# A change to a kernel

A Trainium2 kernel in raw Bass. Each change is traced through the code before it is run; then its result is given, and at the end why.

## The inputs

From the reference program:

~~~python
kernel_name = 'mk_hybrid_d1_jaxref_r8_20dd0f'
~~~

The reference program's inputs, by name, type and shape:

~~~text
L0_attn_a_x: float32 [16, 256, 128]
L0_attn_a_Wq: float32 [128, 128]
L0_attn_a_bq: float32 [128]
L0_attn_a_Wk: float32 [128, 128]
L0_attn_a_bk: float32 [128]
L0_attn_a_Wv: float32 [128, 128]
L0_attn_a_bv: float32 [128]
L0_attn_a_Wo: float32 [128, 128]
L0_attn_a_bo: float32 [128]
L0_attn_b_c_attn_w: float32 [128, 384]
L0_attn_b_c_attn_b: float32 [384]
L0_attn_b_c_proj_w: float32 [128, 128]
L0_attn_b_c_proj_b: float32 [128]
L0_ffn_gate_w: float32 [64, 128]
L0_ffn_gate_bias: float32 [64]
L0_ffn_Wg: float32 [64, 88, 128]
L0_ffn_Wu: float32 [64, 88, 128]
L0_ffn_Wd: float32 [64, 128, 88]
L0_ffn_Sg: float32 [176, 128]
L0_ffn_Su: float32 [176, 128]
L0_ffn_Sd: float32 [128, 176]
~~~

## The kernel

This version passes the check below. Parts that the changes do not touch are left out, as marked.

~~~python
from contextlib import ExitStack
import numpy as np
import concourse.bass as bass
from concourse import mybir
F32 = mybir.dt.float32
F32R = mybir.dt.float32r
F16 = mybir.dt.float16
BF16 = mybir.dt.bfloat16
I32 = mybir.dt.int32
ACT = mybir.ActivationFunctionType
ALU = mybir.AluOpType
AX = mybir.AxisListType
P = 128
D = 128
BATCH, SEQ = 16, 256
TOKENS = BATCH * SEQ
TILE = 512
NTILES = TOKENS // TILE
NSUB = TILE // P
HEADS, HD = 16, 8
QUADS = HEADS // 4
EXPERTS, INNER = 64, 88
GROUPS, GSIZE, TOP_GROUPS = 8, 8, 4
ROUTED = EXPERTS * INNER
SHARED = 2 * INNER
SHARED_UNITS = 2
LN_EPS = 1e-5
FLOW_EPS = 1e-6
NEG = -1.0e30
SCALE = 1.0 / float(np.sqrt(HD))
NSUBS = TOKENS // P
PAIRS = NSUBS // 2
U32 = mybir.dt.uint32
RUN = 4
TAIL = 2 * P
HALF = P // 2
SLOTS = 5
LOCAL = 304
LOCAL_PAD = 320
TILE_RUNS = 32
MTILES = 368
MGROUPS = MTILES // 4
DUMP = MTILES * TILE_RUNS
RUN_ROWS = DUMP + PAIRS * P
SENT_ROWS = NSUBS * LOCAL_PAD
SHIFT = 12288.0
CHUNKS = 3
UNITS = SHARED_UNITS * NTILES
EARLY = 8
UNIT = 8
XS, WS, HS, TS = 64.0, 16.0, 16.0, 64.0
GUW = 4 * INNER
YS = 16.0
ROUND = 12582912.0
FAR = 1024
# ... lines 56 to 58 left out
    def then(ins):
        steps[0] += 1
        ins.then_inc(made, 1)
        pool.wait_ge(made, steps[0])
    def quadrant(t, a, b):
        return t[a * EXPERTS:(a + 1) * EXPERTS, b * EXPERTS:(b + 1) * EXPERTS]
# ... lines 65 to 106 left out
def rows_of(g, parity, k, r):
    return g.qk_dram[parity, k].rearrange("h (i r d) t -> r (h i) d t", r=4, d=HD)[r]
def store_fixed(g, sp):
    sp.wait_ge(g.cleared, 2)
    for k in range(2):
        for u in range(2):
            sp.dma_start(rows_of(g, u, k, 3), g.fixed[:, k, :]).then_inc(g.fixed_stored, 16)
    sp.wait_ge(g.fixed_stored, 64)
def store_parts(g, sp, n):
    for k in range(2):
        sp.wait_ge(g.split, 2 * n + k + 1)
        for r in range(3):
            sp.dma_start(rows_of(g, n % 2, k, r), g.parts[:, k, r, :]).then_inc(g.qk_stored[n % 2], 16)
def load_stacked(g, sp, b):
    n, c = divmod(b, 2)
    sp.wait_ge(g.qk_stored[n % 2], 96 * (n // 2 + 1))
    for k, dst in enumerate((g.q_st, g.k_st)):
        src = g.qk_dram[n % 2, k].rearrange("h p t -> p h t")
        sp.dma_start(dst[:, b % 4, :, :], src[:, :, c * SEQ:(c + 1) * SEQ]).then_inc(g.qk_loaded[b % 4], 16)
KEYS = 64.0
AREA = 3 * P
def layernorm(nc, g, tag, logits, ins=None, masks=False):
    with ExitStack() as ctx:
        def sb(n, s, d=F32): return ctx.enter_context(nc.sbuf_tensor(f"{tag}_{n}", s, d))
# ... lines 131 to 135 left out
        C, V = len(centre), len(var)
# ... lines 137 to 142 left out
        if first:
# ... lines 144 to 148 left out
            LOADS = 6 + 2 * QUADS * 4
# ... lines 150 to 154 left out
            def _(sp):
                pairs = [(stacked[0][:], ins["wq_b"]), (stacked[1][:], ins["wk_b"]), (wv[:], ins["wv_b"]), (g.wo_b[:], ins["wo_b"]),
                         (g.bo_b[:], ins["bo_b"]), (bv[:], ins["bv_b"].rearrange("o d -> d o"))]
                for h in range(QUADS):
                    for i in range(4):
                        at = h * 32 + i * HD
                        for k, name in enumerate(("bq_b", "bk_b")):
                            pairs.append((g.bqk[at:at + HD, k:k + 1], ins[name][32 * i:32 * i + HD, h:h + 1]))
                for dst, src in pairs:
                    sp.dma_start(dst, src, allow_slow_non_contiguous=True).then_inc(loaded, 16)
                sp.wait_ge(loaded, 16 * LOADS)
        if masks:
            @block.sync
            def _(sp):
                store_fixed(g, sp)
                store_parts(g, sp, 0)
                load_stacked(g, sp, 0)
                load_stacked(g, sp, 1)
# ... lines 173 to 211 left out
        def _(act):
            act.preload_act_table_set("natural_log_exp_and_others")
            if first:
                act.activation(w16[:, 0, :], g.wqkv_a[:], ACT.Copy, scale=WS).then_inc(flow_hi, 1)
            for n in range(NTILES + 2):
                if n < NTILES:
# ... lines 218 to 236 left out
                if first and n == 3:
                    act.activation(g.bias_hi[:], g.bias[:], ACT.Copy)
                    act.activation(bias16[:], g.bias[:], ACT.Copy).then_inc(flow_bias, 1)
                if first and n == 6:
                    act.wait_ge(loaded, 16 * LOADS)
                    for k in range(2):
                        act.activation(g.w16[:, 0, k, :].rearrange("p (h i d) -> p h i d", h=QUADS, d=HD), heads[k], ACT.Copy, scale=WS)
                    act.activation(g.w16[:, 0, 2, :], wv[:], ACT.Copy, scale=WS).then_inc(weights_hi, 1)
            if logits:
                act.preload_act_table_set("sigmoid_and_others")
# ... lines 247 to 289 left out
            def then(ins):
                steps[0] += 1
                ins.then_inc(made, 1)
                pool.wait_ge(made, steps[0])
# ... lines 294 to 305 left out
def routing(nc, g, tag):
    with ExitStack() as ctx:
        def sb(n, s, d=F32): return ctx.enter_context(nc.sbuf_tensor(f"{tag}_{n}", s, d))
        sem = g.sems(tag)
        N = NSUBS * EXPERTS
        FIRST, SECOND = slice(0, N // 2), slice(N // 2, N)
# ... lines 312 to 314 left out
        NG = NSUBS * GROUPS
# ... lines 316 to 339 left out
        def _(act):
# ... lines 341 to 343 left out
            def turned_rows(k):
                act.wait_ge(turned, k + 1)
                act.activation(g.xw[:, 4 * k:4 * k + 4, :].rearrange("p b c -> p (b c)"), g.bank[k % 2].bitcast(F16),
                               ACT.Copy).then_inc(copied, 1)
            def taken(u):
                act.wait_ge(gate_up, u + 1)
                if u >= 3:
                    act.wait_ge(down_done, u - 2)
                act.activation(silu[u % 3][:], ps_gate[u % 2][0:INNER, :], ACT.Silu, scale=1.0 / (XS * WS)).then_inc(silu_done, 1)
                if u >= 3:
                    act.wait_ge(h_ready, u - 2)
                act.activation(up[u % 3][:], ps_up[u % 2][0:INNER, :], ACT.Copy, scale=1.0 / (XS * WS)).then_inc(up_copied, 1)
            def placed(half):
                act.wait_ge(ranked, half + 1)
                act.wait_ge(start_ready, 1)
                for k in range(PAIRS // 2):
                    q = half * PAIRS // 2 + k
                    act.activation(g.place[:, q, :], ps_rank[:, k, :], ACT.Identity, bias=start4[:, q:q + 1]).then_inc(place_ready, 1)
            for u in range(UNITS):
                if u < 8:
                    turned_rows(u)
# ... lines 365 to 368 left out
        def _(pool):
            for u in range(UNITS):
                pool.wait_ge(silu_done, u + 1)
                pool.wait_ge(up_copied, u + 1)
                pool.tensor_tensor(silu[u % 3][:], silu[u % 3][:], up[u % 3][:], ALU.mult).then_inc(h_ready, 1)
# ... lines 374 to 376 left out
            def link(ins):
                steps[0] += 1
                ins.then_inc(chain, 1)
                dve.wait_ge(chain, steps[0])
            def add(v):
                dve.wait_ge(down_done, SHARED_UNITS * (v + 1))
                x = g.x_res[:, v * TILE:(v + 1) * TILE]
                dve.tensor_tensor(x, ps_down[v % 2], x, ALU.add).then_inc(added, 1)
# ... lines 385 to 471 left out
        def _(pe):
            def turn(k):
                if k >= 2:
                    pe.wait_ge(copied, k - 1)
                out = g.bank[k % 2].bitcast(F16)
                for b in range(4):
                    at = slice((4 * k + b) * P, (4 * k + b + 1) * P)
                    pe.transpose(out[:, 2 * b * P:(2 * b + 1) * P], g.xh[:, at], g.ident16[:])
                    m = pe.transpose(out[:, (2 * b + 1) * P:(2 * b + 2) * P], g.xl[:, at], g.ident16[:])
                m.then_inc(turned, 1)
# ... lines 482 to 494 left out
            def down(u):
                c = u % SHARED_UNITS
                pe.wait_ge(h_ready, u + 1)
                v = u // SHARED_UNITS
                if c == 0 and v >= 2:
                    pe.wait_ge(added, v - 1)
                pe.matmul(ps_down[v % 2], g.sd[:, c, :], silu[u % 3][:], start=(c == 0), stop=(c == SHARED_UNITS - 1)).then_inc(down_done, 1)
            def count(half):
                pe.wait_ge(picked_ready, half + 1)
                for k in range(PAIRS // 2):
                    q = half * PAIRS // 2 + k
                    m = pe.matmul(ps_count[:, q:q + 1], picked[:, q * P:(q + 1) * P], g.ones16[:, 0:1], start=True, stop=True)
                return m
            def rank(half):
                if half:
                    pe.wait_ge(place_ready, PAIRS // 2)
                else:
                    pe.wait_ge(start_ready, 1)
                for k in range(PAIRS // 2):
                    q = half * PAIRS // 2 + k
                    m = pe.matmul(ps_rank[:, k, :], picked[:, q * P:(q + 1) * P], g.tri16[:], start=True, stop=True)
                m.then_inc(ranked, 1)
            for u in range(UNITS):
                if u < 8:
                    turn(u)
# ... lines 520 to 530 left out
            rank(0)
            down(UNITS - 2)
            down(UNITS - 1)
            rank(1)
def dispatch(nc, g, tag):
    with ExitStack() as ctx:
        def sb(n, s, d=F32): return ctx.enter_context(nc.sbuf_tensor(f"{tag}_{n}", s, d))
        sem = g.sems(tag)
        N = NSUBS * EXPERTS
        scores, picked, runs, before, ends = g.scores, g.picked, g.runs, g.before, g.ends
# ... lines 541 to 547 left out
        both, first, used = (summed[:, k, :] for k in range(3))
# ... lines 549 to 561 left out
        (offsets_ready, pick_ready, rows_ready, sent_act, padded, chain, tiles_ready,
         owner_ready, parts_ready, passed_ready, table_parts, table_copied, seen_ready,
         latest_made, latest_ready, origin_ready, masked, total_ready, weighed, hi_ready, lo_ready, wT_ready, wT_copied,
         spot_ready, looked, compared, product_ready, sent_dve, bounds_ready) = (
             sem(n) for n in ("offsets_ready", "pick_ready", "rows_ready", "sent_act", "padded", "chain",
                              "tiles_ready", "owner_ready", "parts_ready", "passed_ready",
                              "table_parts", "table_copied", "seen_ready",
                              "latest_made", "latest_ready", "origin_ready", "masked", "total_ready", "weighed", "hi_ready",
                              "lo_ready", "wT_ready", "wT_copied", "spot_ready", "looked", "compared", "product_ready", "sent_dve", "bounds_ready"))
        written = [sem(f"written{k}") for k in range(SLOTS)]
# ... lines 572 to 585 left out
        K = SLOTS * PAIRS
# ... lines 587 to 608 left out
            def offsets(b):
                half = slice((b % 2) * EXPERTS, (b % 2 + 1) * EXPERTS)
                if b >= 2 * EARLY:
                    pe.wait_ge(owner_ready, b // 2 - EARLY + 1)
                pe.matmul(ps_z[b % 2], g.place[half, b // 2, :], g.owner[half, b // 2, 0:LOCAL], start=True, stop=False)
                pe.matmul(ps_z[b % 2], g.ones16[half, :], g.minus4[half, 0:LOCAL], start=False, stop=True).then_inc(offsets_ready, 1)
            def copied(k):
                q, c = divmod(k, SLOTS)
                if c == 4 and q % 2:
                    pe.wait_ge(sent_dve, q // 2 + 1)
                else:
                    pe.wait_ge(sent_act, k + 1 - q // 2)
# ... lines 621 to 700 left out
        def _(act):
            def weights_taken(r):
                h, u = divmod(r, 2)
                act.wait_ge(wT_ready, r + 1)
                if r == 0:
                    act.wait_ge(lo_ready, 1)
                act.activation((g.w_hi, g.w_lo)[h][:, 8 * u:8 * u + 8, :].rearrange("p q t -> p (q t)"), ps_wT, ACT.Copy).then_inc(wT_copied, 1)
            for k in range(K):
                q, c = divmod(k, SLOTS)
# ... lines 710 to 712 left out
                if q >= 1:
                    act.wait_ge(written[c], (16 if c < 4 else 32) * q)
                act.activation(sent[:, c, :], ps_rows[k % 2], ACT.Copy).then_inc(sent_act, 1)
                if k == 40:
                    act.wait_ge(weighed, 1)
                    act.activation(hi, scores[:], ACT.Copy).then_inc(hi_ready, 1)
                if k in (67, 72, 77):
                    weights_taken((k - 67) // 5)
            weights_taken(3)
        @block.gpsimd
        def _(pool):
            pool.iota(spot_i[:], pattern=[[TILE_RUNS * P, CHUNKS], [1, TILE_RUNS]], base=0, channel_multiplier=TILE_RUNS).then_inc(spot_ready, 1)
            pool.tensor_tensor(scores[:], picked[:], scores[:], ALU.mult).then_inc(masked, 1)
            pool.wait_ge(spot_ready, 1)
            pool.tensor_copy(spot[:], spot_i[:]).then_inc(spot_ready, 1)
# ... lines 728 to 746 left out
        def _(dve):
            steps = [0]
            def link(ins):
                steps[0] += 1
                ins.then_inc(chain, 1)
                dve.wait_ge(chain, steps[0])
            def rounded(out):
                link(dve.tensor_scalar(out, out, ROUND, None, ALU.add))
                link(dve.tensor_scalar(out, out, ROUND, None, ALU.subtract))
            def choose(b):
                dve.wait_ge(offsets_ready, b + 1)
                if b >= 4:
                    dve.wait_ge(rows_ready, SLOTS * (b // 2 - 1))
                dve.tensor_tensor(pick[:, b % 4, :, 0:LOCAL], ps_z[b % 2].unsqueeze(1).to_broadcast([P, RUN, LOCAL]),
                                  nth4[:].unsqueeze(2).to_broadcast([P, RUN, LOCAL]), ALU.is_equal).then_inc(pick_ready, 1)
            def tail_sent(q):
                k = SLOTS * q + 4
                dve.wait_ge(rows_ready, k + 1)
                if q >= 1:
                    dve.wait_ge(written[4], 32 * q)
                dve.tensor_copy(sent[:, 4, :], ps_rows[k % 2]).then_inc(sent_dve, 1)
            def aside(b):
# ... lines 769 to 816 left out
                elif b == 5:
                    dve.wait_ge(masked, 1)
                    link(dve.tensor_reduce(total[:], w3, AX.X, ALU.add))
                    link(dve.tensor_scalar(total[:], total[:], 1e-20, None, ALU.add))
# ... lines 821 to 871 left out
def experts(nc, g, tag):
    with ExitStack() as ctx:
        def sb(n, s, d=F32): return ctx.enter_context(nc.sbuf_tensor(f"{tag}_{n}", s, d))
# ... lines 875 to 888 left out
        G = MGROUPS
        block = ctx.enter_context(nc.Block())
        @block.sync
        def _(sp):
            for s in range(G):
                sp.wait_ge(y_ready, s + 1)
                rows = g.y_table[s * P:(s + 1) * P, :].rearrange("(i r) (j d) -> (r j) i d", r=TILE_RUNS, d=2 * D)
                sp.dma_start(rows, y[s % 4][:].rearrange("p i h d -> p i (h d)")).then_inc(stored[s % 4], 16)
            for k in range(4):
                sp.wait_ge(stored[k], 16 * (G // 4))
# ... lines 899 to 901 left out
            def part(tensor, start, n):
                return tensor[:].rearrange("p e c -> p (e c)")[:, bass.ds(start, n)]
            def three(out, a_hi, a_lo, b_hi, b_lo):
                pe.matmul(out, a_hi, b_hi, start=True, stop=False)
                pe.matmul(out, a_hi, b_lo, start=False, stop=False)
                return pe.matmul(out, a_lo, b_hi, start=False, stop=True)
            into, out_of = [None] * G, [None] * G
            def read(m):
                _, at[m] = nc.values_load_multi_w_load_instructions(
                    g.expert[0:1, 4 * m:4 * m + 4], engines=[mybir.EngineType.PE], min_val=0, max_val=(EXPERTS - 1) * UNIT,
                    skip_runtime_bounds_check_because="the table holds min(count, EXPERTS - 1) times a unit")
                into[m] = [None] * 4
            def address_in(m, tiles):
                for i in tiles:
                    into[m][i] = [part(g.gu[k], (at[m][i] * (INNER // UNIT)).with_bounds(min_val=0, max_val=(EXPERTS - 1) * INNER), INNER) for k in range(4)]
                    for w in into[m][i]:
                        pe.lower_ap(w, for_matmul_weights=True)
            def address_out(m):
                out_of[m] = [[part(g.wd[k], (at[m][i] * (D // UNIT)).with_bounds(min_val=0, max_val=(EXPERTS - 1) * D), D) for k in range(2)] for i in range(4)]
                for i in range(4):
                    for w in out_of[m][i]:
                        pe.lower_ap(w)
# ... lines 924 to 971 left out
        def _(act):
            for s in range(G + 2):
                if s < G:
# ... lines 975 to 977 left out
                    act.activation(xT[s % 3][:], ps_T[s % 2].bitcast(F16).rearrange("p (h j r) -> p h r j", h=2, j=RUN),
                                   ACT.Copy).then_inc(xT_ready, 1)
                if 1 <= s <= G:
                    m = s - 1
# ... lines 982 to 985 left out
                if s >= 2:
                    m = s - 2
                    act.wait_ge(h_ready, m + 1)
                    if m >= 3:
                        act.wait_ge(down_done, m - 2)
                    act.activation(hh[m % 3][:], h[m % 3][:], ACT.Copy).then_inc(hh_ready, 1)
        @block.vector
        def _(dve):
# ... lines 994 to 1012 left out
            def load(s):
                pool.indirect_dma_start(
                    out=xg[s % 4][:], out_offset=None, in_=g.x_table,
                    in_offset=bass.IndirectOffsetOnAxis(ap=g.origin[:, s:s + 1].bitcast(U32), axis=0)).then_inc(loaded[s % 4], 16)
# ... lines 1017 to 1029 left out
def combine(nc, g, tag, out_dram):
    with ExitStack() as ctx:
        def sb(n, s, d=F32): return ctx.enter_context(nc.sbuf_tensor(f"{tag}_{n}", s, d))
# ... lines 1033 to 1049 left out
            def fetch(out, q, slot):
                return pool.indirect_dma_start(
                    out=out.rearrange("p j h d -> p (j h d)"), out_offset=None, in_=g.y_table,
                    in_offset=bass.IndirectOffsetOnAxis(ap=g.row[:, q, slot:slot + 1].bitcast(U32), axis=0))
# ... lines 1054 to 1064 left out
            def tables(out, n, b, at, half):
                own = g.owner[half, b // 2, at]
                pe.matmul(out[:, 0:P], own, g.place[half, b // 2, :], start=True, stop=False)
                pe.matmul(out[:, 0:P], g.minus4[half, at], g.ones16[half, :], start=False, stop=True)
                pe.matmul(out[:, n:n + P], own, g.w_hi[half, b // 2, :], start=True, stop=True)
                return pe.matmul(out[:, 2 * n:2 * n + P], own, g.w_lo[half, b // 2, :], start=True, stop=True)
            def halves_of(b):
                return slice((b % 2) * EXPERTS, (b % 2 + 1) * EXPERTS)
            def tail_tables(q):
                if q >= 1:
                    pe.wait_ge(tail_back, q)
                for b in (2 * q, 2 * q + 1):
                    half = halves_of(b)
                    m = tables(ps_tail[half, :], P, b, slice(TAIL, LOCAL_PAD), half)
                m.then_inc(tail_made, 1)
            def block_tables(b):
                if b >= 2:
                    pe.wait_ge(block_back, b - 1)
                for c in range(2):
                    m = tables(ps_block[b % 2][:, c * P:], 2 * P, b, slice(c * P, (c + 1) * P), halves_of(b))
                m.then_inc(block_made, 1)
            def products(out, y, select):
                pe.matmul(out, y[:, 0, :], select[:, 0, :], start=False, stop=False)
                pe.matmul(out, y[:, 0, :], select[:, 1, :], start=False, stop=False)
                pe.matmul(out, y[:, 1, :], select[:, 0, :], start=False, stop=False)
# ... lines 1090 to 1118 left out
        def _(act):
            def copy_block(b):
                act.wait_ge(block_made, b + 1)
                if b >= 2:
                    act.wait_ge(block_back, b - 1)
                act.activation(weight[:, b % 2, :, :], ps_block[b % 2].rearrange("p (k t) -> p k t", k=3)[:, 1:3, :],
                               ACT.Copy).then_inc(block_copied, 1)
            def take(b):
                act.wait_ge(summed, b + 1)
                act.activation(g.x_res[:, b * P:(b + 1) * P], ps_out[b % 3], ACT.Copy, scale=1.0 / (TS * YS)).then_inc(added, 1)
            for q in range(PAIRS):
                act.wait_ge(tail_made, q + 1)
                if q >= 1:
                    act.wait_ge(tail_back, q)
                act.activation(weight_t[:], ps_tail[:, P:3 * P].rearrange("p (k t) -> p k t", k=2), ACT.Copy).then_inc(tail_copied, 1)
                copy_block(2 * q)
                if q == 0:
                    act.activation(unit[:], g.ident[:], ACT.Copy, scale=TS * YS).then_inc(unit_made, 1)
                else:
                    take(2 * q - 2)
# ... lines 1139 to 1145 left out
            def select(out, offset, weights, n):
                for j in range(RUN):
                    i = dve.scalar_tensor_tensor(out[:, j, :, :], offset.unsqueeze(1).to_broadcast([P, 2, n]), float(j), weights,
                                                 ALU.is_equal, ALU.mult)
                return i
# ... lines 1151 to 1162 left out
            def _(sp):
                for n in range(NTILES):
                    at = slice(n * TILE, (n + 1) * TILE)
                    sp.wait_ge(added, NSUB * (n + 1))
                    sp.dma_start(out_dram[:, at], g.x_res[:, at]).then_inc(stored, 16)
                sp.wait_ge(stored, 16 * NTILES)
def flow_attention(nc, g, ins, tag):
    with ExitStack() as ctx:
        def sb(n, s, d=F32): return ctx.enter_context(nc.sbuf_tensor(f"{tag}_{n}", s, d))
# ... lines 1172 to 1199 left out
        N = NTILES
        PER = EXPERTS // NTILES
        COLS = PER * INNER
# ... lines 1203 to 1214 left out
        def by_expert(ap):
            return ap.rearrange("p (e c) -> p e c", c=INNER)
        def cols(s):
            t, b = s // 2, s % 2
            return slice(b * SEQ + t * P, b * SEQ + (t + 1) * P)
        @block.sync
        def _(sp):
# ... lines 1222 to 1237 left out
            def running(out, src):
                pe.matmul(out[0], g.tri[:], src[0], start=True, stop=True)
                pe.matmul(out[1], g.tri[:], src[1], start=True, stop=False)
                return pe.matmul(out[1], g.ones[:], src[0], start=False, stop=True)
# ... lines 1242 to 1256 left out
            def cumulate(i):
                pe.wait_ge(qk_ready, i + 1)
                halves = [qk[:, i % 2, 2 * t:2 * t + 2, :] for t in range(2)]
                running([ps_cum[:, 0:512], ps_cum[:, 512:1024]], halves).then_inc(cum_ready, 1)
            def key_values(j, s):
                n = 4 * j + s
                pe.wait_ge(kv_ready, n + 1)
                if n >= 2:
                    pe.wait_ge(mixed, n - 1)
                for c in range(2):
                    at = slice(c * 512, (c + 1) * 512)
                    out = ps_kv[s % 2][:, at]
                    m = pe.matmul(out, g.tri[:], kv[:, n % 5, at], start=True, stop=True)
                m.then_inc(kvcum_ready, 1)
            def states(j):
                pe.wait_ge(v_copied, min(j + 2, N))
                pe.wait_ge(vs_ready, j + 1)
                for b in range(2):
                    m = pe.matmul(ps_state[:, b * D:(b + 1) * D], qk[:, j % 2, b, D:2 * D], v[:, j % 2, b, :], start=True, stop=True)
                m.then_inc(states_ready, 1)
                pe.wait_ge(qs_ready, j + 1)
                for b in range(2):
                    m = pe.transpose(ps_qT[:, b * P:(b + 1) * P], qs[:, j % 2, 2 + b, :], g.ident[:])
                m.then_inc(states_ready, 1)
# ... lines 1281 to 1323 left out
        def _(act):
            def take(i):
                act.wait_ge(qkv_ready, i + 1)
                if i >= 2:
                    act.wait_ge(kv_ready, 4 * (i - 1))
                    act.wait_ge(states_ready, 2 * (i - 1))
                act.activation(qk[:, i % 2, :, :].rearrange("p s d -> p (s d)"), ps_qk, ACT.Sigmoid, scale=1.0 / (XS * WS)).then_inc(qk_ready, 1)
                act.activation(v[:, i % 2, :, :].rearrange("p s d -> p (s d)"), ps_v, ACT.Copy, scale=1.0 / (XS * WS)).then_inc(v_copied, 1)
                act.wait_ge(qk_ready, i + 1)
                for a, b in ((0, D), (D, 0)):
                    m = act.activation(qke[:, :, a:a + D], qk[:, i % 2, :, b:b + D], ACT.Identity, bias=eps[:, 0:1])
                m.then_inc(qke_ready, 1)
            take(0)
            act.wait_ge(s_loaded, 48)
            act.activation(s_stage[:], s_stage[:], ACT.Copy, scale=WS).then_inc(s_hi, 1)
            act.wait_ge(s_hi, 1)
            for k in range(2):
                m = act.activation(g.sgu[:, :, 2 * k * INNER:(2 * k + 1) * INNER], by_expert(s_stage[:, k, :]), ACT.Copy)
            m.then_inc(s_hi, 1)
            for i in range(N + 2):
                done = i - 2
                if done >= 0:
                    act.wait_ge(oT_ready, done + 1)
                    if done >= 1:
                        act.wait_ge(proj_ready, done)
                    act.activation(oT[:], ps_oT, ACT.Copy).then_inc(oT_copied, 1)
                if i < N:
                    act.activation(early[:, i:i + 1], eps[:], ACT.Exp)
                j = i - 1
                if 0 <= j < N:
                    act.wait_ge(state_masked, j + 1)
                    if j >= 2:
                        act.wait_ge(oT_ready, j - 1)
                    act.activation(qT[:, j % 2, :, :].rearrange("p b t -> p (b t)"), ps_qT, ACT.Copy).then_inc(qT_copied, 1)
                if i < N:
                    act.wait_ge(cons_ready, i + 1)
# ... lines 1360 to 1367 left out
                    act.wait_ge(w_loaded, 48 * i + 48)
                    act.activation(w_stage[0][:], w_stage[0][:], ACT.Copy, scale=WS)
                    act.activation(w_stage[1][:], w_stage[1][:], ACT.Copy, scale=WS)
                    act.activation(d_stage[:], d_stage[:], ACT.Copy, scale=WS).then_inc(w_hi, 1)
                    act.wait_ge(w_hi, 2 * i + 1)
                    for k in range(2):
                        act.activation(g.gu[2 * k][:, i * PER:(i + 1) * PER, :], by_expert(w_stage[k][:]), ACT.Copy)
                    act.activation(g.wd[0][:, i * PER:(i + 1) * PER, :], d_stage[:], ACT.Copy).then_inc(w_hi, 1)
        @block.vector
        def _(dve):
            steps = [0]
            def link(ins):
                steps[0] += 1
                ins.then_inc(chain, 1)
                dve.wait_ge(chain, steps[0])
            def by_head(ap):
                return ap.rearrange("p (n d) -> p n d", d=HD)
            def over_head(small):
                return small.unsqueeze(3).to_broadcast([P, 4, HEADS, HD])
            def heads(ap):
                return ap.rearrange("p s (h d) -> p s h d", d=HD)
# ... lines 1389 to 1475 left out
            def heads(ap):
                return ap.rearrange("p s (h d) -> p s h d", d=HD)
            def over_head(small):
                return small.unsqueeze(3).to_broadcast([P, 4, HEADS, HD])
# ... lines 1480 to 1512 left out
def softmax_attention(nc, g, tag):
    with ExitStack() as ctx:
        def sb(n, s, d=F32): return ctx.enter_context(nc.sbuf_tensor(f"{tag}_{n}", s, d))
        sem = g.sems(tag)
        q_st, k_st, plain, parts, maxrows = g.q_st, g.k_st, g.plain, g.parts, g.maxrows
        vv = sb("vv", [P, 2, 4, HEADS, 32])
        prob = [sb(f"prob{k}", [P, 4, AREA]) for k in range(3)]
        neg = sb("neg", [P, 2, 3, HEADS])
        avT = sb("avT", [P, 2, 4, SEQ])
        inv = sb("inv", [P, HEADS])
        o = sb("o", [P, 2, 2, D])
        oT = sb("oT", [P, SEQ])
        ring = [g.psum[:, 1024 * k:1024 * (k + 1)].rearrange("p (i c) -> p i c", c=512) for k in range(3)]
        ps_av = g.bank[6]
        ps_x = g.bank[7]
        (s_ready, m_ready, link, mrow_ready, mT_ready, q_ready, sT_ready, p_ready, masked, av_ready, av_copied, turned,
         inverted, o_ready, oT_ready, oT_copied, proj_ready, added, v_raw, v_ready, vv_cleared) = (
             sem(n) for n in ("s_ready", "m_ready", "link", "mrow_ready", "mT_ready", "q_ready", "sT_ready", "p_ready",
                              "masked", "av_ready", "av_copied", "turned", "inverted", "o_ready", "oT_ready", "oT_copied",
                              "proj_ready", "added", "v_raw", "v_ready", "vv_cleared"))
        qk_raw, qk_plain, split, split_hi, cleared = g.qk_raw, g.qk_plain, g.split, g.split_hi, g.cleared
        stored, loaded = g.qk_stored, g.qk_loaded
        B = BATCH
        UNITS = 4 * B
        SLOTS = UNITS + 8 + 2 + 8
        block = ctx.enter_context(nc.Block())
        def span(t):
            return slice(t * P, (t + 1) * P)
        def plan(k, half):
            s, q = divmod(k, 4)
            job = None
            at = (q, half)
            if at == (0, 0) and 0 <= s - 4 < B:
                job = ("turn_o", s - 4)
            if at == (0, 1) and s % 2 == 0 and s // 2 + 1 < NTILES:
                job = ("raw", s // 2 + 1, 0)
            if at == (0, 1) and s % 2 == 1 and s // 2 < NTILES:
                job = ("value", s // 2)
            if at == (1, 0) and 0 <= s - 4 < B:
                job = ("out", s - 4)
            if at == (1, 1) and 0 <= s - 1 < B:
                job = ("rows", s - 1)
            if at == (2, 0) and s % 2 == 0 and s // 2 + 1 < NTILES:
                job = ("raw", s // 2 + 1, 1)
            if at == (2, 1) and 0 <= s - 3 < B:
                job = ("turn", s - 3, 0)
            if at == (3, 0) and 0 <= s - 3 < B:
                job = ("turn", s - 3, 1)
            return job
        def banks(use):
            return ring[use[1] % 2 if use[0] == "first" else 2]
        def vacated(engine, use):
            kind, n = use
            if kind == "first" and n >= 2:
                engine.wait_ge(m_ready, n - 1)
            if kind == "second" and n >= 1:
                engine.wait_ge(p_ready, n)
        def left(engine, job):
# ... lines 1571 to 1573 left out
            elif kind == "value":
                engine.wait_ge(v_ready, n + 1)
            elif kind == "rows":
                engine.wait_ge(q_ready, n + 1)
# ... lines 1578 to 1584 left out
        def _(sp):
            for s in range(B):
                n = s // 2 + 1
                if s % 2 == 0 and n < NTILES:
                    store_parts(g, sp, n)
                b = s + 2
                if b < B:
                    if b >= 4:
                        sp.wait_ge(sT_ready, 2 * 4 * (b - 3))
                    load_stacked(g, sp, b)
        @block.gpsimd
        def _(pool):
            pool.memset(vv[:, :, :, :, HD:], 0.0).then_inc(vv_cleared, 1)
            pool.wait_ge(vv_cleared, 1)
            pool.memset(vv[:, :, :, :, HD], 1.0).then_inc(vv_cleared, 1)
            def halves(n, k):
                hi = (1, 0)[k]
                pool.wait_ge(qk_plain, 2 * n + k + 1)
                if n >= 1:
                    pool.wait_ge(stored[(n - 1) % 2], 96 * ((n - 1) // 2 + 1))
                pool.tensor_copy(parts[:, k, hi, :], plain[:, k, :])
                pool.tensor_copy(parts[:, k, 2, :], plain[:, k, :]).then_inc(split_hi, 1)
                pool.wait_ge(split_hi, 2 * n + k + 1)
                pool.tensor_tensor(parts[:, k, 1 - hi, :], plain[:, k, :], parts[:, k, 2, :], ALU.subtract).then_inc(split, 1)
            for k in range(SLOTS):
                u = k - 8
                if 0 <= u < UNITS:
                    pool.wait_ge(p_ready, 2 * u + 2)
                    for c in range(0, 3, 2):
                        blk = prob[u % 3][:, :, c * P:(c + 1) * P]
                        m = pool.affine_select(out=blk, in_=blk, compare_op=ALU.is_ge, fill=0.0, base=0,
                                               pattern=[[0, 4], [1, P]], channel_multiplier=-1)
                    m.then_inc(masked, 1)
                for half in range(2):
                    job = plan(k, half)
                    if job and job[0] == "raw":
                        halves(job[1], job[2])
        @block.tensor
        def _(pe):
            last = [None]
            def own_bank(job):
                if last[0] is not None:
                    left(pe, last[0])
                last[0] = job
            def three(out, a_hi, a_lo, b_hi, b_lo):
                pe.matmul(out, a_hi, b_hi, start=True, stop=False)
                pe.matmul(out, a_hi, b_lo, start=False, stop=False)
                return pe.matmul(out, a_lo, b_hi, start=False, stop=True)
            def work(job):
                own_bank(job)
                kind, n = job[0], job[1]
                if kind == "raw":
                    x = slice(n * TILE, (n + 1) * TILE)
                    three(ps_x, g.w16[:, 0, job[2], :], g.w16[:, 1, job[2], :], g.xh[:, x], g.xl[:, x]).then_inc(qk_raw, 1)
                elif kind == "value":
                    for c in range(4):
                        x = slice(n * TILE + c * P, n * TILE + (c + 1) * P)
                        m = three(ps_x[:, c * P:(c + 1) * P], g.xh[:, x], g.xl[:, x], g.w16[:, 0, 2, :], g.w16[:, 1, 2, :])
                    m.then_inc(v_raw, 1)
                elif kind == "rows":
                    pe.wait_ge(mrow_ready, n + 1)
                    for h in range(QUADS):
                        for t in range(2):
                            a = h * SEQ + t * P
                            m = pe.transpose(ps_x.bitcast(F16)[:, a:a + P], maxrows[:, n % 2, t, h, :], g.ident16[:])
                    m.then_inc(mT_ready, 1)
                elif kind == "turn":
                    pe.wait_ge(av_copied, 2 * n + 2)
                    for q in range(4):
                        m = pe.transpose(ps_x[:, q * P:(q + 1) * P], avT[:, n % 2, q, span(job[2])], g.ident[:])
                    m.then_inc(turned, 1)
                elif kind == "turn_o":
                    pe.wait_ge(o_ready, 2 * n + 2)
                    for t in range(2):
                        m = pe.transpose(ps_x[:, span(t)], o[:, n % 2, t, :], g.ident[:])
                    m.then_inc(oT_ready, 1)
                else:
                    pe.wait_ge(oT_copied, n + 1)
                    pe.matmul(ps_x[:, 0:SEQ], g.wo_b[:], oT[:], start=True, stop=True).then_inc(proj_ready, 1)
            for k in range(SLOTS):
                for half in range(2):
                    u = k - 8
                    first, second = k < UNITS, 0 <= u < UNITS
                    if first:
                        b, h = divmod(k, 4)
                        out = banks(("first", 2 * k + half))
                        vacated(pe, ("first", 2 * k + half))
                        for n in range(2):
                            diagonal = out[:, n, 0:AREA].rearrange("p (c k) -> p c k", k=P)[:, 0:3:2, :]
                            pe.matmul(diagonal, g.ident_b[:], g.mask_key[:].rearrange("p (c k) -> p c k", k=P), start=True, stop=False)
                        if h == 0 and half == 0:
                            pe.wait_ge(loaded[b % 4], 16 * 2 * (b // 4 + 1))
                    if second:
                        b2, h2 = divmod(u, 4)
                        out2 = banks(("second", 2 * u + half))
                        if h2 == 0 and half == 0:
                            pe.wait_ge(q_ready, b2 + 1)
                        vacated(pe, ("second", 2 * u + half))
                    for t in range(2):
                        if first:
                            for n in range(2):
                                i = 2 * half + n
                                rows = slice(32 * i, 32 * i + 24)
                                m = pe.matmul(out[:, n, 2 * t * P:(2 * t + 1) * P], q_st[rows, b % 4, h, span(t)],
                                              k_st[rows, b % 4, h, span(t)], start=False, stop=(t == 1))
                        if second:
                            for n in range(2):
                                i = 2 * (1 - half) + n
                                rows = slice(32 * i, 32 * i + 25)
                                m2 = pe.matmul(out2[:, n, t * SEQ:SEQ + t * P], k_st[rows, b2 % 4, h2, span(t)],
                                               q_st[rows, b2 % 4, h2, t * P:SEQ], start=True, stop=True)
                    if first:
                        for n in range(2):
                            i = 2 * half + n
                            rows = slice(32 * i, 32 * i + 24)
                            m = pe.matmul(out[:, n, P:2 * P], q_st[rows, b % 4, h, span(1)], k_st[rows, b % 4, h, span(0)],
                                          start=True, stop=True)
                        m.then_inc(s_ready, 1)
                    if second:
                        m2.then_inc(sT_ready, 1)
                    u = k - 10
                    if half == 1 and 0 <= u < UNITS:
                        b, h = divmod(u, 4)
                        pe.wait_ge(masked, u + 1)
                        if h == 0:
                            pe.wait_ge(v_ready, b // 2 + 1)
                        if u >= 2 and u % 2 == 0:
                            pe.wait_ge(av_copied, u // 2)
                        at = slice((u % 2) * SEQ, (u % 2 + 1) * SEQ)
                        for t in range(2):
                            for i in range(4):
                                m = pe.matmul(ps_av[32 * i:32 * i + 32, at][:, t * P:], vv[:, b // 2 % 2, 2 * (b % 2) + t, 4 * h + i, :],
                                              prob[u % 3][:, i, t * SEQ:SEQ + t * P], start=(t == 0), stop=(t == 1))
                        m.then_inc(av_ready, 1)
                    job = plan(k, half)
                    if job:
                        work(job)
        @block.scalar
        def _(act):
            def work(job):
                kind, n = job[0], job[1]
                if kind == "raw":
                    act.wait_ge(qk_raw, 2 * n + job[2] + 1)
                    if n >= 1:
                        act.wait_ge(split, 2 * (n - 1) + job[2] + 1)
                    act.activation(plain[:, job[2], :], ps_x, ACT.Identity, bias=g.bqk[:, job[2]:job[2] + 1],
                                   scale=1.0 / (XS * WS)).then_inc(qk_plain, 1)
                elif kind == "value":
                    act.wait_ge(v_raw, n + 1)
                    if n == 0:
                        act.wait_ge(vv_cleared, 2)
                    if n >= 2:
                        act.wait_ge(av_ready, 4 * 2 * (n - 1))
                    act.activation(vv[:, n % 2, :, :, 0:HD], ps_x.rearrange("p (s h d) -> p s h d", s=4, d=HD), ACT.Copy,
                                   scale=1.0 / (XS * WS)).then_inc(v_ready, 1)
                elif kind == "turn_o":
                    act.wait_ge(oT_ready, n + 1)
                    if n >= 1:
                        act.wait_ge(proj_ready, n)
                    act.activation(oT[:], ps_x[:, 0:SEQ], ACT.Copy).then_inc(oT_copied, 1)
            for k in range(SLOTS):
                for half in range(2):
                    u = k - 8
                    if 0 <= u < UNITS:
                        act.wait_ge(sT_ready, 2 * u + half + 1)
                        if u >= 3 and half == 0:
                            act.wait_ge(av_ready, u - 2)
                        act.activation(prob[u % 3][:, 2 * (1 - half):2 * (1 - half) + 2, :], banks(("second", 2 * u + half))[:, :, 0:AREA],
                                       ACT.Exp, scale=SCALE).then_inc(p_ready, 1)
                    u = k - 10
                    if half == 1 and 0 <= u < UNITS and u % 2 == 1:
                        b, h = divmod(u, 4)
                        act.wait_ge(av_ready, u + 1)
                        if b >= 2 and h == 1:
                            act.wait_ge(turned, 2 * (b - 1))
                        act.activation(avT[:, b % 2, h - 1:h + 1, :].rearrange("p h t -> p (h t)"), ps_av, ACT.Copy).then_inc(av_copied, 1)
                    job = plan(k, half)
                    if job:
                        work(job)
        @block.vector
        def _(dve):
            steps = [0]
            def chained(ins):
                steps[0] += 1
                ins.then_inc(link, 1)
                dve.wait_ge(link, steps[0])
            def work(job):
                kind, n = job[0], job[1]
                if kind == "rows":
                    dve.wait_ge(mT_ready, n + 1)
                    at = q_st[:, n % 4, :, :]
                    dve.tensor_tensor(at, ps_x.bitcast(F16).rearrange("p (h t) -> p h t", t=SEQ), at, ALU.add).then_inc(q_ready, 1)
                elif kind == "turn":
                    t = job[2]
                    dve.wait_ge(turned, 2 * n + t + 1)
                    if n >= 2:
                        dve.wait_ge(oT_ready, n - 1)
                    if n >= 1 or t >= 1:
                        dve.wait_ge(o_ready, 2 * n + t)
                    av = ps_x.rearrange("p (n e) -> p n e", e=32)
                    dve.reciprocal(inv[:], av[:, :, HD]).then_inc(inverted, 1)
                    dve.wait_ge(inverted, 2 * n + t + 1)
                    dve.tensor_tensor(
                        o[:, n % 2, t, :].rearrange("p (n d) -> p n d", d=HD), av[:, :, 0:HD],
                        inv[:].unsqueeze(2).to_broadcast([P, HEADS, HD]), ALU.mult).then_inc(o_ready, 1)
                elif kind == "out":
                    dve.wait_ge(proj_ready, n + 1)
                    x = g.x_res[:, n * SEQ:(n + 1) * SEQ]
                    dve.scalar_tensor_tensor(x, ps_x[:, 0:SEQ], g.bo_sum[:, 0:1], x, ALU.add, ALU.add).then_inc(added, 1)
            dve.wait_ge(cleared, 3)
            for k in range(SLOTS):
                for half in range(2):
                    if k < UNITS:
                        b, h = divmod(k, 4)
                        n = 2 * k + half
                        dve.wait_ge(s_ready, n + 1)
                        if b >= 2 and h == 0 and half == 0:
                            dve.wait_ge(mrow_ready, b - 1)
                        head = 4 * h + 2 * half
                        dve.tensor_reduce(neg[:, b % 2, :, head:head + 2].rearrange("p c i -> p i c"),
                                          banks(("first", n))[:, :, 0:AREA].rearrange("p i (c k) -> p i c k", k=P),
                                          AX.X, ALU.max, negate=True).then_inc(m_ready, 1)
                        if h == 3 and half == 1:
                            dve.wait_ge(m_ready, n + 1)
                            if b >= 2:
                                dve.wait_ge(mT_ready, b - 1)
                            chained(dve.tensor_tensor(neg[:, b % 2, 1, :], neg[:, b % 2, 1, :], neg[:, b % 2, 2, :], ALU.min))
                            rows = maxrows[:, b % 2, :, :, :].rearrange("p t h (i r) -> p t (h i) r", r=32)
# ... lines 1813 to 1816 left out
def setup(nc, g, ins, tag, first):
    with ExitStack() as ctx:
        sem = g.sems(tag)
        loaded, made, inverted = sem("loaded"), sem("made"), sem("inverted")
        iota = ctx.enter_context(nc.sbuf_tensor(f"{tag}_iota", [P, 4 * 2 * HEADS], I32))
# ... lines 1822 to 1843 left out
            def then(ins):
                k[0] += 1
                ins.then_inc(made, 1)
                pool.wait_ge(made, k[0])
# ... lines 1848 to 1864 left out
        def _(dve):
            dve.wait_ge(made, normal_step[0])
            dve.reciprocal(g.inv_normal[:], g.normal[:]).then_inc(inverted, 1)
            dve.wait_ge(gate_hi, 1)
            dve.scalar_tensor_tensor(g.gate16[:, 1, :], g.gate_wT[:], WS, g.gate16[:, 0, :], ALU.mult, ALU.subtract).then_inc(gate_lo, 1)
        @block.scalar
        def _(act):
            act.wait_ge(loaded, 16 * loads[0])
            act.activation(g.gate16[:, 0, :], g.gate_wT[:], ACT.Copy, scale=WS).then_inc(gate_hi, 1)
def build(nc, ins, outT):
    with ExitStack() as ctx:
# ... lines 1876 to 1878 left out
        def sems(tag):
            def sem(n):
                g.held.append(nc.alloc_semaphore(name=f"{tag}_{n}"))
                return g.held[-1]
            return sem
        g.sems = sems
        def sb(n, s, d=F32): return ctx.enter_context(nc.sbuf_tensor(n, s, d))
        g.psum = ctx.enter_context(nc.psum_tensor("psum", [P, 8 * 512], F32))
        g.bank = [g.psum[:, k * 512:(k + 1) * 512] for k in range(8)]
# ... lines 1888 to 1892 left out
        g.earlier, g.same_expert, g.first_half, g.same_half = (sb(n, [P, P]) for n in ("earlier", "same_expert", "first_half", "same_half"))
# ... lines 1894 to 1900 left out
        g.x_table = nc.dram_tensor("x_table", [SENT_ROWS, RUN * 2 * D], F16, kind="Internal").ap()
        g.y_table = nc.dram_tensor("y_table", [RUN_ROWS, RUN * 2 * D], F16, kind="Internal").ap()
        g.qk_dram = nc.dram_tensor("qk_scratch", [2, 2, QUADS, P, TILE], F16, kind="Internal").ap()
        def constants(c2, tag):
            def sc(n, s, d=F32): return c2.enter_context(nc.sbuf_tensor(f"{tag}_{n}", s, d))
            g.wqkv_a, g.wo_a, g.bo_a = sc("wqkv_a", [P, 3 * D]), sc("wo_a", [P, D]), sc("bo_a", [P, 1])
            g.tri, g.ident_f = sc("tri", [P, P]), sc("ident_f", [P, P])
            g.wqkv16, g.bias16 = sc("wqkv16", [P, 2, 3 * D], F16), sc("bias16", [P, 3 * D], F16)
            g.bias, g.bias_hi = sc("bias", [P, 3 * D]), sc("bias_hi", [P, 3 * D], F16)
            g.unit, g.flow_eps = sc("unit", [P, P], F16), sc("eps", [P, 1])
            g.normal, g.inv_normal = sc("normal", [P, 4, 2 * HEADS]), sc("inv_normal", [P, 4, 2 * HEADS])
        def moe(tag, out_dram):
            with ExitStack() as c3:
                def sk(n, s, d=F32): return c3.enter_context(nc.sbuf_tensor(f"{tag}_{n}", s, d))
# ... lines 1915 to 1936 left out
        with ExitStack() as keep:
            constants(keep, "flow")
            def sf(n, s, d=F32): return keep.enter_context(nc.sbuf_tensor(f"flow_{n}", s, d))
# ... lines 1940 to 1944 left out
        with ExitStack() as keep:
            def sa(n, s, d=F32): return keep.enter_context(nc.sbuf_tensor(f"attn_{n}", s, d))
            g.xh, g.xl = sa("xh", [P, TOKENS], F16), sa("xl", [P, TOKENS], F16)
            g.ident_b, g.mask_key = sa("ident_b", [P, P], BF16), sa("mask_key", [P, 2 * P], BF16)
            g.q_st, g.k_st = sa("q_st", [P, 4, QUADS, SEQ], F16), sa("k_st", [P, 4, QUADS, SEQ], F16)
            g.plain, g.parts = sa("plain", [P, 2, TILE]), sa("parts", [P, 2, 3, TILE], F16)
            g.fixed, g.maxrows = sa("fixed", [P, 2, TILE], F16), sa("maxrows", [P, 2, 2, QUADS, P], F16)
# ... lines 1952 to 1961 left out
    def cat(*x): return np.ascontiguousarray(np.concatenate(x, axis=0))
    cw, cb = np.asarray(a["L0_attn_b_c_attn_w"]), np.asarray(a["L0_attn_b_c_attn_b"])
    def stack(w, b, ones):
        ws, bs = np.zeros((D, QUADS, 4, 4, HD), f), np.zeros((QUADS, 4, 4, HD), f)
        for r in range(3):
            ws[:, :, :, r, :] = w.reshape(D, QUADS, 4, HD)
            bs[:, :, r, :] = b.reshape(QUADS, 4, HD)
        if ones:
            bs[:, :, 3, 0:2] = 1.0
        return ws.reshape(D, QUADS, P), np.ascontiguousarray(bs.reshape(QUADS, P).T)
# ... lines 1972 to 1993 left out
def kernel(**inputs):
    import concourse.bacc as _bacc
    from concourse.bass_utils import run_bass_kernel_spmd as _run
    nc = _bacc.Bacc("TRN2", target_bir_lowering=False, num_devices=1)
    arrays, ins = {}, {}
    for name, a in lay_out(inputs).items():
        arrays[f"in_{name}_dram"] = a
        ins[name] = nc.dram_tensor(f"in_{name}_dram", a.shape, mybir.dt.from_np(a.dtype), kind="ExternalInput").ap()
    outT = nc.dram_tensor("outT_dram", (D, TOKENS), F32, kind="ExternalOutput").ap()
    build(nc, ins, outT)
    r = _run(nc, [arrays], core_ids=[0])
    return np.ascontiguousarray(r.results[0]["outT_dram"].T).reshape(BATCH, SEQ, D)
~~~

## The check

Each version is built for the chip and then run in the instruction-level simulator with its race detector on. The run must end, and the outputs must be finite and agree with the reference within bounds. A version can fail by a data race, a semaphore race, a deadlock, NaN or inf, wrong values, a read of memory that it has not written, or a refusal by the build. The simulator fills memory that was never written with NaN and refuses most reads of bytes that still belong to an earlier tile.

## Change 1, to the kernel above

~~~diff
--- before.py
+++ after.py
@@ -1649,7 +1649,7 @@
                             m = pe.transpose(ps_x.bitcast(F16)[:, a:a + P], maxrows[:, n % 2, t, h, :], g.ident16[:])
                     m.then_inc(mT_ready, 1)
                 elif kind == "turn":
-                    pe.wait_ge(av_copied, 2 * n + 2)
+                    pe.wait_ge(av_copied, 4 * n + 4)
                     for q in range(4):
                         m = pe.transpose(ps_x[:, q * P:(q + 1) * P], avT[:, n % 2, q, span(job[2])], g.ident[:])
                     m.then_inc(turned, 1)
@@ -1703,19 +1703,21 @@
                     if second:
                         m2.then_inc(sT_ready, 1)
                     u = k - 10
-                    if half == 1 and 0 <= u < UNITS:
+                    if 0 <= u < UNITS:
                         b, h = divmod(u, 4)
-                        pe.wait_ge(masked, u + 1)
-                        if h == 0:
-                            pe.wait_ge(v_ready, b // 2 + 1)
-                        if u >= 2 and u % 2 == 0:
-                            pe.wait_ge(av_copied, u // 2)
+                        t = half
+                        if t == 0:
+                            pe.wait_ge(masked, u + 1)
+                            if h == 0:
+                                pe.wait_ge(v_ready, b // 2 + 1)
+                            if u >= 2:
+                                pe.wait_ge(av_copied, u - 1)
                         at = slice((u % 2) * SEQ, (u % 2 + 1) * SEQ)
-                        for t in range(2):
-                            for i in range(4):
-                                m = pe.matmul(ps_av[32 * i:32 * i + 32, at][:, t * P:], vv[:, b // 2 % 2, 2 * (b % 2) + t, 4 * h + i, :],
-                                              prob[u % 3][:, i, t * SEQ:SEQ + t * P], start=(t == 0), stop=(t == 1))
-                        m.then_inc(av_ready, 1)
+                        for i in range(4):
+                            m = pe.matmul(ps_av[32 * i:32 * i + 32, at][:, t * P:], vv[:, b // 2 % 2, 2 * (b % 2) + t, 4 * h + i, :],
+                                          prob[u % 3][:, i, t * SEQ:SEQ + t * P], start=(t == 0), stop=(t == 1))
+                        if t == 1:
+                            m.then_inc(av_ready, 1)
                     job = plan(k, half)
                     if job:
                         work(job)
@@ -1752,12 +1754,12 @@
                         act.activation(prob[u % 3][:, 2 * (1 - half):2 * (1 - half) + 2, :], banks(("second", 2 * u + half))[:, :, 0:AREA],
                                        ACT.Exp, scale=SCALE).then_inc(p_ready, 1)
                     u = k - 10
-                    if half == 1 and 0 <= u < UNITS and u % 2 == 1:
+                    if half == 1 and 0 <= u < UNITS:
                         b, h = divmod(u, 4)
                         act.wait_ge(av_ready, u + 1)
-                        if b >= 2 and h == 1:
+                        if b >= 2 and h == 0:
                             act.wait_ge(turned, 2 * (b - 1))
-                        act.activation(avT[:, b % 2, h - 1:h + 1, :].rearrange("p h t -> p (h t)"), ps_av, ACT.Copy).then_inc(av_copied, 1)
+                        act.activation(avT[:, b % 2, h, :], ps_av[:, (u % 2) * SEQ:(u % 2 + 1) * SEQ], ACT.Copy).then_inc(av_copied, 1)
                     job = plan(k, half)
                     if job:
                         work(job)
~~~

### Trace

**1. The hunks in order.**
- PE "turn" wait: `av_copied` goes from `2 * n + 2` to `4 * n + 4`. It guards `avT` and bank 7.
- PE value products: one visit per unit `u` (slot k = u + 10, half 1, both t) becomes two visits (t = half). `masked`, `v_ready` and `av_copied` are now waited on at half 0 only. The `av_copied` wait goes from `u // 2` at even u to `u - 1` at every u >= 2. It touches `ps_av` (bank 6), `vv` and `prob[u % 3]`. `av_ready` still rises once per u.
- ACT copy: once per pair (512 columns) becomes once per u, with 256 columns of `ps_av` going to `avT[:, b % 2, h, :]`. The `turned` wait moves from h == 1 to h == 0.

**2. Counts on `av_copied`.** There is now one increment per u, so 64 in all. Turn of n needs u = 4n..4n+3 copied, which is 4n + 4 increments. For n = 0 that is 4, for n = 15 it is 64. The last is reached by u = 63 at ACT slot 73 half 1, while `turn 15` sits at s = 18, q = 2, half 1, which is slot 74. Some bodies of `left` are left out. Among the printed users of the semaphore, every wait has been rescaled, and the counts agree.

**3. Does any wait close a cycle?** For u at PE slot u + 10 half 0:
- `masked` u + 1 comes from Pool slot u + 8, after `p_ready` 2u + 2, which is ACT's Exp at slot u + 8.
- `av_copied` u - 1 comes from the copy of u - 2 at ACT slot u + 8 half 1. That copy needs `av_ready` u - 1, given at PE slot u + 8 half 1.
- ACT's copy of u at slot u + 10 half 1 needs `av_ready` u + 1. PE gives that at the same slot and half, before its job.
- `v_ready` for b = 2 (u = 8, slot 18) needs value 1, placed at slot 12 half 1.

All producers lie earlier, so these waits make no cycle.

**4. `avT` reuse.** ACT now writes h = 0 of parity b % 2 alone, so the wait belongs at h == 0. For b = 2 (u = 8, slot 18), `turned` >= 2 means both turns of n = 0, issued at slots 14 half 1 and 15 half 0. For b = 15, `turned` >= 28 covers n = 13. Later h follow on the same engine. The reuse is guarded.

**5. Accumulation bits.** At half 0, `start=(t == 0)` clears the bank's bits on each written quadrant and writes 256 columns, i in 0..3 taking separate 32-partition quadrants. At half 1, t = 1 adds into columns P: of the same `at`. What touches bank 6 in between? The half-0 job uses `ps_x`, bank 7, and the score rings use banks 0 to 5. The bits of t = 0 survive. The start of unit u also clears the bits of u - 1's columns, but the Trainium skill's PSUM page states that `first_mm` clears bits and not data, and u - 1's group is already closed. Values stay right.

**6. `prob` and `vv` reuse.** Exp of u at half 0 waits `av_ready` u - 2, which is the completion of u - 3. `av_ready` still sits on the last t = 1 matmul, after all t = 0 reads. Value n >= 2 waits `av_ready` 8(n - 1): for n = 2 that is 8, so units 0..7 have finished with parity 0. Both remain sound.

**7. Bank 6 between PE and ACT.** The old pairing wrote units 2j and 2j + 1, let ACT copy all 512 columns, and held the next even u with `av_copied >= u // 2`. PE never wrote bank 6 while ACT could read it. Is that still so?

Unit u = 10 writes columns 0:256 at slot 20 half 0, waiting `av_copied` >= 9, which means copies 0..8. The copy of u = 9 (columns 256:512) is ACT's slot 19 half 1, after `av_ready` 10. Nothing in the changed block makes PE wait for copy 9. The byte ranges are disjoint, yet all partitions of one 2 KiB bank are shared.

**8. Does another wait supply that order?** PE at slot 20 half 0 has a second job with u2 = 12, and `vacated` waits `p_ready` >= 24. Increment 24 is Exp of unit 11 half 1, at ACT slot 19 half 1. In ACT's program that Exp precedes the copy of unit 9 in the same half, so reaching 24 proves nothing about the copy.
- `masked` >= 11 descends from `p_ready` 22, earlier still.
- The first job's `m_ready` comes from DVE, on scores.
- The `loaded` and `q_ready` waits descend from older slots.
- The job at slot 20 half 0 runs after the value products.
- At slot 19 half 1, q = 3 gives no job.

The copy of unit 9 and the t = 0 matmuls of unit 10 stay unordered.

**9. First and last trips.** u = 0 has no predecessor. At u = 1 (slot 11 half 0) there is no `av_copied` wait at all, since u >= 2 fails. PE waits `p_ready` >= 6, which is Exp of unit 2 half 1 at ACT slot 10 half 1, just ahead of the copy of unit 0. So PE may write columns 256:512 while ACT reads 0:256.

At the end, u = 62 at slot 72 has neither first nor second work. It needs only `masked` 63 and `av_copied` 61 (copy 60), while copy 61 is at ACT slot 71 half 1, behind the last Exp. Again nothing holds the pair apart.

**10. Is sharing a bank harmless with disjoint columns?** The Trainium skill's PSUM page says the opposite: two engines in one bank and quadrant at once collide, different columns included, with wrong reads, and semaphores must guard by bank. A TensorE write against a ScalarE read is one of the measured pairs. The four i cover all quadrants, and ACT reads all 128 partitions.

**11. Operand legality.** `ps_av[:, 0:256]` and `avT[:, b % 2, h, :]` are both [128, 256] fp32 from offset 0 or 1024 bytes. ScalarE may read PSUM. No build objection appears.

**12. Forecast.** Counts, cycles, accumulation bits and SBUF reuse hold. The one fault is that the copy of unit u - 1 from bank 6 is not ordered before PE's writes of unit u into the same bank, from u = 1 on. A detector that compares bytes only would let it through, since the columns are disjoint. A bank-aware check should report a PSUM conflict, and that is the expected first failure.

Verdict before the run: it fails with a data race (chance of passing: 22 in 100).

### Result

The version failed with a data race.

~~~text
PsumBankConflict: PSUM bank conflict (core 0): PE WRITE(psum) and the earlier Activation READ(psum) both use PSUM bank 6, partitions 0-31, and nothing orders them: the earlier instruction is Activation instruction #710 and engine PE is only synchronized with Activation instructions through #709.
Prior Instruction I-26278 : ACT Activation wait:S[attn_av_ready]>=1 out=[dt.float32@attn_avT_set:[[2048, 128], [1, 256]]] in=[dt.float32@psum_set+3072:[[4096, 128], [1, 256]], 0, 1, 0] func=ActivationFunctionType.Copy  update:S[attn_av_copied]++1
Current Instruction I-23452 :  PE Matmult wait:S[attn_masked]>=2 out=[dt.float32@psum_set+3328:[[4096, 32], [1, 256]]] in=[dt.float32@attn_prob1_set:[[1536, 128], [1, 256]], dt.float32@attn_vv_set+128:[[4096, 128], [1, 32]]] start_tensor_calc=True stop_tensor_calc=False tile_size=(128, 32) tile_position=(0, 0) 
~~~

## Trying a fix

Steps 7 to 10 found this fault. Activation #710 is unit 0's copy from element 3072. The Matmult with `attn_masked>=2` is unit 1's t = 0 write at 3328, bank 6. `pe.wait_ge(av_copied, u - 1)`, starting at u = 2, requires one copy too few.

~~~diff
--- before.py
+++ after.py
@@ -1711,6 +1711,6 @@
                             if h == 0:
                                 pe.wait_ge(v_ready, b // 2 + 1)
-                            if u >= 2:
-                                pe.wait_ge(av_copied, u - 1)
+                            if u >= 1:
+                                pe.wait_ge(av_copied, u)
                         at = slice((u % 2) * SEQ, (u % 2 + 1) * SEQ)
                         for i in range(4):
~~~

At slot u + 10 half 0, PE now waits for copies 0 to u - 1, so ACT has left bank 6 before either visit writes it. The new risk is a cycle: copy u - 1 sits at ACT slot u + 9 half 1 and needs `av_ready` u, given by PE in that same earlier slot. Its Exp and `turned` waits also have earlier producers. The left-out bodies and a second hidden fault are the remaining doubt. Chance of passing: 93 in 100.

The patched version passed the check.

The pass confirms that PE's writes of unit u are now ordered after the copy of unit u - 1, and that no deadlock appears; the patched version was not run on a chip. The patch cures the fault with the order that the shared bank requires. It gives up overlap of that copy with the next unit's matmuls, while the copy per unit and the two visits stay.

## Why change 1 failed

The deciding rule is in the Trainium skill's PSUM page: two engines in one bank and quadrant at once conflict, even at disjoint columns. Before the change, one copy took both halves after both units, and each even u waited `av_copied` for `u // 2`. By the skill a chip is harmed too if the accesses overlap: `PSUM_COLLISION`, with wrong data read. That is not run.

The trace in hindsight. The forecast was right. Steps 7, 9 and 10 hold and decide the case: the missing order, the pair that the message later named, and the bank rule. Two details need correction. Step 11's "offset 0 or 1024 bytes" holds for `ps_av[:, 0:256]` and its other half, counted from the bank's start, while `avT[:, b % 2, h, :]` starts at 4096 * (b % 2) + 1024 * h bytes. The wait of step 1 guards `avT`, while bank 7 is left to `own_bank`, whose `left` is partly left out. The result settles what step 12 left open: the checker counts the bank, not only the bytes. The pass of the patched version agrees with the rescaled counts, cycle check and reuse checks of steps 2 to 6, as far as a simulator run can show.

To carry over. When one PSUM evacuation is split into smaller copies of disjoint columns, check that each TensorE write waits for every earlier read of the same bank and quadrant by another engine, and not only for the last read of its own columns.
